# A change to a kernel

A Trainium2 kernel in raw Bass. Each change is traced through the code before it is run; then its result is given, and at the end why.

## The inputs

The reference program's inputs, by name, type and shape:

~~~text
x: float32 [4, 256, 256]
ctx_2048: float32 [4, 256, 256]
g_xattn: float32 [2]
g_ffn: float32 [2]
L0_xattn_w: float32 [256]
L0_xattn_u: float32 [256]
L0_ffn_w_gate: float32 [1024, 256]
L0_ffn_w_up: float32 [1024, 256]
L0_ffn_w_down: float32 [256, 1024]
L1_xattn_Wq: float32 [256, 256]
L1_xattn_Wk: float32 [256, 256]
L1_xattn_Wv: float32 [256, 256]
L1_ffn_gate_w: float32 [64, 256]
L1_ffn_gu_w: float32 [64, 128, 256]
L1_ffn_dp_w: float32 [64, 256, 64]
L1_ffn_sh_gate_w: float32 [64, 256]
L1_ffn_sh_up_w: float32 [64, 256]
L1_ffn_sh_down_w: float32 [256, 64]
L1_ffn_sh_gate1_w: float32 [1, 256]
~~~

## The kernel

This version passes the check below. Parts that the changes do not touch are left out, as marked.

~~~python
from contextlib import ExitStack
import numpy as np
import concourse.bass as bass
from concourse import mybir
F32 = mybir.dt.float32
F16 = mybir.dt.float16
BF16 = mybir.dt.bfloat16
I32 = mybir.dt.int32
ALU = mybir.AluOpType
ACT = mybir.ActivationFunctionType
AX = mybir.AxisListType
P = 128
B, S, D = 4, 256, 256
NT = B * S
TT = NT // P
HT = TT // 2
HALF = NT // 2
DK = D // P
INNER = 1024
KI = INNER // P
HEADS, HD = 32, 8
GROUPS = HEADS // 4
E, EI = 64, 64
# ... lines 24 to 34 left out
ACT_SCALE = 16.0
W_SCALE = 64.0
UNSCALE = 1.0 / (ACT_SCALE * W_SCALE)
ROUTING_SCALE = 2.0 ** -6
DOWN_UNSCALE = 1.0 / (ACT_SCALE * W_SCALE * ROUTING_SCALE * W_SCALE)
def bass_flamingo(nc, x_in, ctxT_in, wkv_in, g_in, ffn_in, proj_in, gate_in, gu_in, dp_in,
                  identf_in, identh_in, routing, out):
    with ExitStack() as stack:
        def sb(name, shape, dt=F32):
            return stack.enter_context(nc.sbuf_tensor(name, shape, dt))
        def sem(name):
            return stack.enter_context(nc.semaphore(name))
        def cut(region, start, words):
            return region[:, start:start + words]
        x = sb("x", [P, TT, D])
# ... lines 50 to 57 left out
        xn = sb("xn", [P, TT, D])
        bn = sb("bn", [P, TT, 6])
        mv = sb("mv", [P, TT, 2])
# ... lines 61 to 68 left out
        vaug = sb("vaug", [P, TT, HEADS, HD + 1])
# ... lines 70 to 82 left out
        PW = 2 * DK * P + D
# ... lines 84 to 88 left out
        wk = {n: cut(regW, 1024 * i, 1024).rearrange("p (b n) -> p b n", b=2) for i, n in enumerate(names)}
        st = {n: cut(regW, 6144 + 1028 * i, 1028).rearrange("p (b s n) -> p b s n", b=2, s=2)
              for i, n in enumerate(["O", "Pn", "Qn"])}
        sgm = cut(regW, 0, 1024).rearrange("p (b n) -> p b n", b=2)
        inter = cut(regW, 1024, 1024).rearrange("p (b n) -> p b n", b=2)
        inH = cut(regW, 2048, 512).bitcast(F16).rearrange("p (b n) -> p b n", b=2)
        inL = cut(regW, 2560, 512).bitcast(F16).rearrange("p (b n) -> p b n", b=2)
        NR = 4
        route = cut(regW, 3072, NR * HALF).rearrange("p (b n) -> p b n", b=NR)
        accS = cut(regW, 5120, DK * HALF).rearrange("p (h t) -> p h t", h=DK)
# ... lines 99 to 105 left out
        mwH = [a[:, 0:PW // 2].bitcast(F16) for a in slots]
        mwL = [a[:, PW // 2:PW].bitcast(F16) for a in slots]
# ... lines 108 to 128 left out
        CH = 2 * S
# ... lines 130 to 135 left out
        amax = sb("amax", [P, TT])
        qs = sb("qs", [P, TT])
        rqs = sb("rqs", [P, TT])
        sgs = sb("sgs", [P, TT])
        sus = sb("sus", [P, TT])
        rhs = sb("rhs", [P, TT])
        tiny = sb("tiny", [P, 8])
        so = sb("so", [P, TT])
# ... lines 144 to 150 left out
        ps = stack.enter_context(nc.psum_tensor("ps", [P, 8 * 512], F32))
        def bank(i, n=1):
            return ps[:, 512 * i:512 * (i + n)]
# ... lines 154 to 160 left out
        ld_route = [sem(f"ld_route{i}") for i in range(NR)]
# ... lines 162 to 207 left out
        kn_ready = sem("kn_ready")
        repH = sem("repH")
        repL = sem("repL")
        rep_turned = sem("rep_turned")
        qk_ready = sem("qk_ready")
        hH_ready = sem("hH_ready")
        hL_ready = sem("hL_ready")
        score_done = sem("score_done")
        prob_ready = sem("prob_ready")
        pv_done = sem("pv_done")
        oT_ready = sem("oT_ready")
        o_turned = sem("o_turned")
        x3_done = sem("x3_done")
        logit_done = sem("logit_done")
        LG_ready = sem("LG_ready")
        ex_ready = sem("ex_ready")
        W_ready = sem("W_ready")
        W_turned = sem("W_turned")
        WT_ready = sem("WT_ready")
        mwH_ready = sem("mwH_ready")
        mwL_ready = sem("mwL_ready")
        egate_done = sem("egate_done")
        eup_done = sem("eup_done")
        esilu_done = sem("esilu_done")
        ea_done = sem("ea_done")
        et_done = sem("et_done")
        inter_ready = sem("inter_ready")
        inH_ready = sem("inH_ready")
        inL_ready = sem("inL_ready")
        edown_done = sem("edown_done")
        acc_read = sem("acc_read")
# ... lines 239 to 244 stand in the diff
        KEPT = NW - 1
        LATER = [SHARED - KEPT + j for j in range(KEPT)] + list(range(SHARED - KEPT))
        CHUNKS = [(p, 0) for p in range(SHARED)] + [(SHARED, 2)] + [(p, 1) for p in LATER]
        NCH = len(CHUNKS)
        ENTRY_PAIR = list(range(PAIRS)) + LATER[KEPT:]
        ENTRIES = len(ENTRY_PAIR)
        ENTRY = list(range(PAIRS)) + [SHARED - KEPT + j for j in range(KEPT)] + list(range(PAIRS, ENTRIES))
        LAST_CHUNK = {ENTRY[c]: c for c in range(NCH)}
        EARLY = 3
        SPLIT_AT = {e: e - EARLY if e < PAIRS else e + 4 for e in range(EARLY, ENTRIES)}
        SPLIT_IN = {c: e for e, c in SPLIT_AT.items() if e >= PAIRS}
        LOAD_IN = {}
        for e in range(NS + EARLY, ENTRIES):
            LOAD_IN[SPLIT_AT[e - NS] + 3] = e
        NORM_TILES = [(0, 4), (0, 4), (0, 2), (4, 8), (2, 4), (0, 2), (4, 8), (2, 4), (4, 6), (6, 8), (4, 6), (6, 8)]
        FORMER = {1: 0, 2: 1, 4: 1, 5: 2, 6: 3, 7: 4, 8: 6, 9: 6, 10: 8, 11: 9}
        STEP_NORMS = (0, 3)
        FFN_NORMS = (1, 6)
        SPLIT_NORMS = (2, 4, 5, 7, 8, 9, 10, 11)
        BITS_FROM = 8
        def normed_rows(q):
            return sum(b - a for i, (a, b) in enumerate(NORM_TILES[:q]) if i not in FFN_NORMS)
        def halves_before(q):
            return DK * SPLIT_NORMS.index(q)
        BITS_RUN = 4
        def row_tile(n):
            return 2 * (n // 4) + n % 2
        def of_keys(n):
            return n % 4 < 2
        NG = B * GROUPS
        NGH = NG // 2
# ... lines 276 to 324 left out
        BESIDE_VECTOR = {
# ... lines 326 to 334 left out
            (5, "C"): [("row_sums", 10), ("row_sums", 11), ("rows", 5), ("norm", 9)],
            (6, "B"): [("split_low", 10)],
            (6, "C"): [("weights_low", 9), ("low_halves", 9, 4)],
            (7, "C"): [("split_low", 11), ("row_sums", 12), ("row_sums", 13), ("weights_low", 10), ("rows", 6)],
# ... lines 339 to 342 left out
            (10, "C"): [("row_sums", 15), ("split_low", 13), ("rows", 7)],
# ... lines 344 to 398 left out
            (13, "B"): [("weighted_values", 19, 7), ("scores", 40, 4)],
            (13, "C"): [("scores", 41, 6)],
            (14, "A"): [("scores", 42, 4)],
            (14, "B"): [("weighted_values", 20, 7), ("scores", 43, 4)],
            (14, "C"): [("scores", 44, 6)],
            (15, "A"): [("scores", 45, 4), ("scores", 46, 6)],
            (15, "C"): [("weighted_values", 21, 5), ("weighted_values", 22, 4)],
            (16, "A"): [("scores", 47, 6), ("turn_rows", 14, 5)],
            (16, "C"): [("weighted_values", 23, 7), ("turn_rows", 15, 6)],
            (17, "A"): [("heads_out", 4, 4), ("heads_out", 5, 6)],
            (17, "B"): [("scores", 48, 4), ("scores", 49, 6)],
            (18, "A"): [("scores", 50, 4), ("scores", 51, 6)],
            (18, "C"): [("weighted_values", 24, 7), ("weighted_values", 25, 6), ("scores", 52, 4)],
            (19, "A"): [("scores", 53, 6)],
            (19, "B"): [("scores", 54, 4)],
            (19, "C"): [("scores", 55, 6)],
            (20, "A"): [("weighted_values", 26, 5), ("weighted_values", 27, 7), ("scores", 56, 4)],
            (20, "B"): [("scores", 57, 6), ("scores", 58, 4)],
            (20, "C"): [("scores", 59, 6)],
            (21, "A"): [("weighted_values", 28, 5), ("weighted_values", 29, 7), ("scores", 60, 4)],
            (21, "B"): [("scores", 61, 6), ("scores", 62, 4)],
            (22, "A"): [("weighted_values", 30, 7), ("scores", 63, 4)],
            (22, "B"): [("turn_norm", 10, 6), ("weighted_values", 31, 5)],
            (22, "C"): [("heads_out", 6, 4), ("heads_out", 7, 6)],
            (24, "A"): [("turn_norm", 11, 4)],
            (25, "A"): [("logits", 1, 7)],
            (26, "C"): [("turn_weights", 1, 7)],
        }
        BY_TANH = tuple(range(11, 23)) + (26,)
        def gate_bank(c):
            return 6 if c > SHARED and (c - SHARED) % 2 else 2
# ... lines 430 to 435 stand in the diff
            sp.dma_start(x[:, 0:HT, :], x_rows[:, 0:HT, :]).then_inc(ld_x[0], 16)
            sp.dma_start(identf[:, :], identf_in).then_inc(ld_const, 16)
            sp.dma_start(wkv[:, :, :], wkv_in).then_inc(ld_const, 16)
            sp.dma_start(gates[:, :], g_in).then_inc(ld_const, 16)
            sp.dma_start(identh[:, :], identh_in).then_inc(ld_const, 16)
            sp.dma_start(ctxT[:, :, :], ctxT_in).then_inc(ld_ctx, 16)
            for i in range(3):
                sp.dma_start(fst[i], ffn_in[:, i, :]).then_inc(ld_ffn[i], 16)
            sp.dma_start(proj[:, :, :], proj_in).then_inc(ld_proj, 16)
            sp.dma_start(gate[:, :, :], gate_in).then_inc(ld_proj, 16)
            sp.dma_start(x[:, HT:TT, :], x_rows[:, HT:TT, :]).then_inc(ld_x[1], 16)
            def load_entry(e):
                if e >= NS:
                    sp.wait_ge(mwH_ready, e - NS + 1)
                    sp.wait_ge(mwL_ready, e - NS + 1)
                p = ENTRY_PAIR[e]
                if p == SHARED:
                    to = mst[:, e % NS, 0:2 * DK * P].rearrange("p (b n) -> p b n", n=P)
                    of = gu_in[:, p, :].rearrange("p (b n) -> p b n", n=P)[:, :, 0:EI]
                    for i in range(2):
                        rows = slice(i * EI, (i + 1) * EI)
                        sp.dma_start(to[:, :, rows], of).then_inc(ld_pair[e % NS], 16)
                        sp.dma_start(mst[rows, e % NS, 2 * DK * P:PW], dp_in[0:EI, p, :]).then_inc(ld_pair[e % NS], 16)
                    return
                sp.dma_start(mst[:, e % NS, 0:2 * DK * P], gu_in[:, p, :]).then_inc(ld_pair[e % NS], 16)
                sp.dma_start(mst[:, e % NS, 2 * DK * P:PW], dp_in[:, p, :]).then_inc(ld_pair[e % NS], 16)
            def store_routing(h):
# ... lines 463 to 471 stand in the diff
                load_entry(e)
            store_routing(0)
            sp.wait_ge(y_turned, TT)
            for c in range(NCH):
                p, h = CHUNKS[c]
                if c in LOAD_IN:
                    load_entry(LOAD_IN[c])
# ... lines 479 to 485 stand in the diff
                    row, half = (E, i) if p == SHARED else (2 * p + i, h)
# ... lines 487 to 494 stand in the diff
            def post(ins):
                done[0] += 1
                ins.then_inc(a_ord, 1)
            def settle():
                act.wait_ge(a_ord, done[0])
            event = [0]
            def first_root(n):
                e = event[0]
                event[0] += 1
                act.wait_ge(var_ready, e + 1)
                post(nc.scalar.activation(lnv[:, 0:n], ve[:, e % 2, 0:n], ACT.Ln))
                settle()
                nc.scalar.activation(root[:, e % 2, 0:n], lnv[:, 0:n], ACT.Exp, scale=-0.5).then_inc(root_ready, 1)
                act.wait_ge(root_ready, e + 1)
            def norm_root(q):
                first_root(NORM_TILES[q][1] - NORM_TILES[q][0])
            def rows_root(r):
                first_root(2 * HEADS)
            def abs_sum(m):
                act.wait_ge(ld_ffn[m], 16)
                nc.scalar.activation(fhp[:, :, :], fst[m].rearrange("p (b n) -> p b n", b=2), ACT.Abs,
                                     accum_out=asum[:, m:m + 1]).then_inc(abs_done, 1)
                act.wait_ge(abs_done, m + 1)
            def to_integers(m):
                act.wait_ge(ws_ready, 1)
                nc.scalar.activation(fst[m], fst[m], ACT.Identity, bias=magic[:, 0:1],
                                     scale=rws[:, m:m + 1]).then_inc(fz_ready, 1)
            def clamp_from_below(m):
                act.wait_ge(fz_ready, m + 1)
                nc.scalar.activation(fw[:, 2048 * m:2048 * (m + 1)], fst[m], ACT.Relu,
                                     bias=magic[:, 2:3]).then_inc(fcut, 1)
            def exponentials(c):
# ... lines 527 to 531 left out
                for i in range(2):
                    act.wait_ge(scan_done, c + 1)
                    if c < 2 or i == 0:
                        for n, sign, b in pairs[i]:
                            post(nc.scalar.activation(wk[n][:, s, :], gap, ACT.Relu, bias=b, scale=sign))
                        settle()
                        for n, sign, b in pairs[i]:
                            nc.scalar.activation(wk[n][:, s, :], wk[n][:, s, :], ACT.Exp, scale=-1.0).then_inc(exp_done, 1)
                    else:
                        act.wait_ge(clamp_done, 2 * (c - 2) + 2)
                        for n, sign, b in pairs[i]:
                            nc.scalar.activation(wk[n][:, s, :], wk[n][:, s, :], ACT.Exp, scale=-sign).then_inc(exp_done, 1)
            def reciprocal_guess(c):
# ... lines 545 to 548 left out
                nc.scalar.activation(wk["A"][:, s, :], wk["A"][:, s, :], ACT.Exp, scale=-1.0).then_inc(recip_ready, 1)
            def project(n, b):
# ... lines 551 to 555 left out
                post(nc.scalar.activation(kc[:, j, :], src[:, 0:D], ACT.Copy, scale=UNSCALE))
                if n >= 2:
                    act.wait_ge(sq_read, n - 1)
                nc.scalar.activation(sq[:, n % 2, :], src[:, 0:D], ACT.Square, scale=UNSCALE).then_inc(sq_ready, 1)
                if of_keys(n):
                    post(nc.scalar.activation(vaug[:, t, :, 0:HD],
                                              src[:, D:2 * D].rearrange("p (h d) -> p h d", h=HEADS),
                                              ACT.Copy, scale=UNSCALE))
# ... lines 564 to 566 left out
            def split(n):
# ... lines 568 to 572 left out
                nc.scalar.copy(dst, src).then_inc(repH, 1)
            def turned_rows(n, b):
# ... lines 575 to 577 left out
                nc.scalar.copy(dst[:, :, t * P:(t + 1) * P],
                               src.bitcast(F16).rearrange("p (g t) -> p g t", g=GROUPS)).then_inc(qk_ready, 1)
            def high_halves(q, b0):
                a, b = NORM_TILES[q]
                act.wait_ge(xn_turned, q + 1)
                for k in range(DK):
                    nc.scalar.copy(hH[:, k, a * P:b * P], bank(b0 + k)[:, 0:(b - a) * P]).then_inc(hH_ready, 1)
            def tokens_to_integers(h):
                for j in range(HT):
                    t = h * HT + j
                    act.wait_ge(qs_ready, h + 1)
                    nc.scalar.activation(xn[:, t, :], xn[:, t, :], ACT.Identity,
                                         bias=magic[:, 0:1], scale=rqs[:, t:t + 1]).then_inc(xz_ready, 1)
# ... lines 591 to 596 left out
            def keys_before_steps(h, b0):
# ... lines 598 to 600 left out
                for k in range(DK):
                    nc.scalar.copy(kT[:, k, :], bank(b0 + k)).then_inc(kT_ready, 1)
            def ffn_silu(t, b0):
# ... lines 604 to 606 left out
                nc.scalar.activation(fsg2[t % 2], bank(b0, 2), ACT.Silu, scale=sgs[:, t:t + 1]).then_inc(silu_done, 1)
            def wide_silu(t, i, b):
# ... lines 609 to 612 left out
                nc.scalar.activation(cut(fsg, 512 * i, 512), bank(b), ACT.Silu,
                                     scale=sgs[:, t:t + 1]).then_inc(wsilu_done, 1)
            def ffn_scale(t):
# ... lines 616 to 618 left out
                nc.scalar.activation(fz, fhp[:, t % 2, :], ACT.Identity, bias=magic[:, 0:1],
                                     scale=rhs[:, t:t + 1]).then_inc(hz_ready, 1)
# ... lines 621 to 628 left out
            def probabilities(u, b0):
# ... lines 630 to 632 left out
                elif u in (2, 3):
                    act.wait_ge(hz_ready, HT)
                elif u >= NE:
                    act.wait_ge(pv_done, (u - NE) // 2 + 1)
                nc.scalar.activation(Ex[u % NE], bank(b0, 2).rearrange("p (j n) -> p j n", j=2),
                                     ACT.Exp, scale=float(HD) ** -0.5).then_inc(prob_ready, 1)
            def weights_high(e):
                if e == 0:
                    act.wait_ge(y_turned, TT)
                act.wait_ge(ld_pair[e % NS], 32 * (e // NS + 1 + (e % NS == SHARED % NS and e >= SHARED)))
                if e >= NW:
                    act.wait_ge(edown_done, LAST_CHUNK[e - NW] + 1)
                nc.scalar.activation(mwH[e % NW], mst[:, e % NS, :], ACT.Copy, scale=W_SCALE).then_inc(mwH_ready, 1)
            def exp_logits(h):
# ... lines 647 to 649 left out
                nc.scalar.activation(ez[:, :], LG[:, :, E], ACT.Exp, scale=-1.0).then_inc(ex_ready, 1)
            def turned_weights(h, b):
# ... lines 652 to 654 left out
                nc.scalar.activation(WT[0:E + 1, :], bank(b)[0:E + 1, :], ACT.Copy,
                                     scale=ROUTING_SCALE).then_inc(WT_ready, 1)
# ... lines 657 to 663 left out
            def table_silu():
                nc.scalar.preload_act_table(ACT.Silu)
            def high_context():
                act.wait_ge(const_set, 1)
                act.wait_ge(ld_ctx, 16)
                nc.scalar.activation(ctxH[:, :, :], ctxT[:, :, :], ACT.Copy, scale=ACT_SCALE).then_inc(splitH, 1)
            def high_projections():
                act.wait_ge(ld_proj, 32)
                nc.scalar.activation(projH[:, :, :], proj[:, :, :], ACT.Copy, scale=W_SCALE).then_inc(splitH, 1)
                nc.scalar.activation(gateH[:, :, :], gate[:, :, :], ACT.Copy, scale=W_SCALE).then_inc(splitH, 1)
# ... lines 674 to 788 left out
            wide_silu(4, 1, 6)
            def beside(c, place):
                for name, *at in BESIDE_SCALAR.get((c, place), ()):
                    if name == "exp_logits":
                        exp_logits(*at)
                    elif name == "ffn_scale":
                        ffn_scale(*at)
                    elif name == "ffn_turned":
                        ffn_turned(*at)
                    elif name == "high_halves":
                        high_halves(*at)
                    elif name == "probabilities":
                        probabilities(*at)
                    elif name == "project":
                        project(*at)
                    elif name == "split":
                        split(*at)
                    elif name == "table_exp_tanh":
                        table_exp_tanh(*at)
                    elif name == "table_silu":
                        table_silu(*at)
                    elif name == "turned_rows":
                        turned_rows(*at)
                    elif name == "turned_weights":
                        turned_weights(*at)
                    elif name == "weights_high":
                        weights_high(*at)
                    elif name == "wide_silu":
                        wide_silu(*at)
            def fetch_sums(h):
                if h == 0:
                    act.wait_ge(edown_done, FIRST_DONE + 1)
# ... lines 821 to 834 stand in the diff
                    nc.scalar.activation(sgm[:, c % 2, :], bank(gate_bank(c)), ACT.Silu,
                                         scale=UNSCALE).then_inc(esilu_done, 1)
# ... lines 837 to 842 stand in the diff
                if c < NCH:
                    experts_silu(c)
                beside(c, "A")
                if c >= 1:
                    experts_high(c - 1)
                beside(c, "B")
                if c in SPLIT_IN:
                    weights_high(SPLIT_IN[c])
                if c == FIRST_DONE + 2:
                    fetch_sums(0)
            fetch_sums(1)
        @block.vector
        def _(dve):
            done = [0]
            def post(ins):
                done[0] += 1
                ins.then_inc(v_ord, 1)
            def settle():
                dve.wait_ge(v_ord, done[0])
            def link(ins):
                post(ins)
                settle()
            V = nc.vector
            begun, ended = [0], [0]
            def root_begin(src, n, mul, eps):
                e = begun[0]
                begun[0] += 1
                V.tensor_scalar(ve[:, e % 2, 0:n], src, mul, eps, ALU.mult, ALU.add).then_inc(var_ready, 1)
            def root_end(n, gain):
                e = ended[0]
                ended[0] += 1
                v, r = ve[:, e % 2, 0:n], root[:, e % 2, 0:n]
# ... lines 875 to 900 left out
            def norm(q):
# ... lines 902 to 909 left out
                for t in range(a, b):
                    ins = V.tensor_scalar(xn[:, t, :], x[:, t, :], mv[:, t, 0:1], rstd[:, t - a:t - a + 1],
                                          ALU.subtract, ALU.mult)
# ... lines 913 to 921 left out
            def running_max(c):
# ... lines 923 to 926 left out
                wb = wkv[:, 0, s:s + 1].broadcast_to([P, S])
                for b in range(2):
                    post(V.tensor_tensor_scan(Z["O"][:, b, 1:S + 1], wb, k[:, b, :], NEG, ALU.add, ALU.max))
                settle()
                V.tensor_tensor(W["GAP"], Z["O"][:, :, 0:S], k, ALU.subtract).then_inc(scan_done, 1)
# ... lines 932 to 937 left out
            def sums_a(c):
# ... lines 939 to 941 left out
                for b in range(2):
                    post(V.tensor_tensor_scan(Z["Qn"][:, b, 1:S + 1], W["A2"][:, b, :], W["E2"][:, b, :], 0.0, ALU.mult, ALU.add))
                settle()
            def sums_b(c):
                s, k, v, W, Z = chunk(c)
                for b in range(2):
                    post(V.tensor_tensor_scan(Z["Pn"][:, b, 1:S + 1], W["A2"][:, b, :], W["EV"][:, b, :], 0.0, ALU.mult, ALU.add))
                settle()
                dve.wait_ge(exp_done, 4 * c + 4)
                post(V.tensor_tensor(W["EV"], W["A"], Z["Qn"][:, :, 0:S], ALU.mult))
                post(V.tensor_tensor(W["GAP"], W["A"], Z["Pn"][:, :, 0:S], ALU.mult))
# ... lines 953 to 1005 left out
            def rows(r):
                rows_begin(r)
                rows_end(r)
            def split_low(n):
# ... lines 1010 to 1013 left out
                V.tensor_tensor(lo, src, hi, ALU.subtract).then_inc(repL, 1)
# ... lines 1015 to 1022 left out
            def low_halves(q, b0):
                a, b = NORM_TILES[q]
                for k in range(DK):
                    dve.wait_ge(hH_ready, halves_before(q) + k + 1)
                    V.tensor_tensor(hL[:, k, a * P:b * P], bank(b0 + k)[:, 0:(b - a) * P], hH[:, k, a * P:b * P],
                                    ALU.subtract).then_inc(hL_ready, 1)
# ... lines 1029 to 1035 left out
            def token_scales(h):
                settle()
                hs = slice(h * HT, (h + 1) * HT)
# ... lines 1039 to 1076 left out
            def heads_sum(n, b):
# ... lines 1078 to 1080 left out
                V.tensor_copy(oT[:, (n // GROUPS) % 2, n % GROUPS, :], bank(b)[:, 0:S]).then_inc(oT_ready, 1)
# ... lines 1082 to 1089 left out
            def logits(h, b):
                src = bank(b)
                dve.wait_ge(logit_done, h + 1)
                link(V.tensor_scalar(LG[:, :, 0:E + 1], src.rearrange("p (t e) -> p t e", t=HT)[:, :, 0:E + 1], UNSCALE,
# ... lines 1094 to 1114 left out
            def weights_low(e):
                dve.wait_ge(mwH_ready, e + 1)
                V.scalar_tensor_tensor(mwL[e % NW], mst[:, e % NS, :], W_SCALE, mwH[e % NW],
                                       ALU.mult, ALU.subtract).then_inc(mwL_ready, 1)
            def low_part(i):
                lo, hi, src, scale = ((ctxL, ctxH, ctxT, ACT_SCALE), (projL, projH, proj, W_SCALE),
# ... lines 1121 to 1124 left out
                V.scalar_tensor_tensor(lo[:, :, :], src[:, :, :], scale, hi[:, :, :], ALU.mult,
                                       ALU.subtract).then_inc(splitL, 1)
# ... lines 1127 to 1254 left out
            rows(4)
# ... lines 1256 to 1266 left out
            low_halves(7, 2)
            logits(0, 1)
            weights_low(4)
            weigh(0)
            wide_inner(4, 0, 5)
            wide_inner(4, 1, 7)
            def beside(c, place):
                for name, *at in BESIDE_VECTOR.get((c, place), ()):
                    if name == "ffn_residual":
                        ffn_residual(*at)
                    elif name == "heads_out":
                        heads_out(*at)
                    elif name == "heads_sum":
                        heads_sum(*at)
                    elif name == "logits":
                        logits(*at)
                    elif name == "low_halves":
                        low_halves(*at)
                    elif name == "norm":
                        norm(*at)
                    elif name == "row_sums":
                        row_sums(*at)
                    elif name == "rows":
                        rows(*at)
                    elif name == "split_low":
                        split_low(*at)
                    elif name == "stats":
                        stats(*at)
                    elif name == "weigh":
                        weigh(*at)
                    elif name == "weights_low":
                        weights_low(*at)
# ... lines 1299 to 1332 stand in the diff
                    V.scalar_tensor_tensor(x[:, t, :], bank(OUT_BANK[t // 2])[:, (t % 2) * D:(t % 2 + 1) * D], tgd[:, 0:1],
                                           x[:, t, :], ALU.mult, ALU.add).then_inc(out_ready, 1)
            for c in range(NCH + 1):
                if c < NCH:
                    experts_product(c)
                beside(c, "A")
                if c >= 1:
                    experts_low(c - 1)
                beside(c, "B")
                if c < NCH:
                    experts_weighted(c)
                beside(c, "C")
                if c in SPLIT_IN:
                    weights_low(SPLIT_IN[c])
                if c == FIRST_DONE + 3:
                    experts_residual(0)
            fetch_sums(1)
            experts_residual(1)
        @block.tensor
        def _(pe):
            T = nc.tensor
            reader = {}
            def take(b, sem_value):
                if b in reader:
                    pe.wait_ge(*reader[b])
                reader[b] = sem_value
            def turn_norm(q, b0):
                a, b = NORM_TILES[q]
                if q == 0:
                    pe.wait_ge(ld_const, 64)
                for k in range(DK):
                    if q in FFN_NORMS:
                        take(b0 + k, (xq_ready, DK * FFN_NORMS.index(q) + k + 1))
                    elif q in STEP_NORMS:
# ... lines 1367 to 1369 left out
                for t in range(a, b):
# ... lines 1371 to 1374 left out
                    for k in range(DK):
                        mm = T.transpose(bank(b0 + k)[:, (t - a) * P:(t - a + 1) * P], xn[:, t, k * P:(k + 1) * P], identf[:, :])
                mm.then_inc(xn_turned, 1)
            def three_pass(out_ap, wH, wL, aH, aL):
                n = 0
                for k in range(DK):
                    for w, a in ((wH, aH), (wH, aL), (wL, aH)):
                        mm = T.matmul(out_ap, w(k), a(k), start=(n == 0), stop=(n == 3 * DK - 1))
                        n += 1
                return mm
            def project(n, b):
                t = row_tile(n)
                take(b, (proj_read, n + 1))
                if of_keys(n):
                    pe.wait_ge(splitL, 2)
                    H, L, cols, width = ctxH, ctxL, slice(D, 3 * D), 2 * D
                else:
                    pe.wait_ge(hL_ready, halves_before((2, 4, 8, 9)[t // 2]) + DK)
                    H, L, cols, width = hH, hL, slice(0, D), D
                three_pass(bank(b)[:, 0:width],
                           lambda k: H[:, k, t * P:(t + 1) * P], lambda k: L[:, k, t * P:(t + 1) * P],
                           lambda k: projH[:, k, cols], lambda k: projL[:, k, cols]).then_inc(proj_done, 1)
            def turn_rows(n, b):
                take(b, (qk_ready, n + 1))
                pe.wait_ge(repL, n + 1)
                for g in range(GROUPS):
                    mm = T.transpose(bank(b).bitcast(F16)[:, g * P:(g + 1) * P],
                                     rep[:, n % 2, 4 * g:4 * g + 4, :, :], identh[:, :])
                mm.then_inc(rep_turned, 1)
            def turn_y(h, b0):
# ... lines 1405 to 1407 left out
                for j in range(HT):
                    for k in range(DK):
                        mm = T.transpose(bank(b0 + j // 2)[:, (j % 2) * D + k * P:(j % 2) * D + (k + 1) * P],
                                         YN[:, k, j * P:(j + 1) * P], identf[:, :])
                    mm.then_inc(y_turned, 1)
            def widen(t, w, b, n):
                j = t % HT
                for k in range(DK):
                    mm = T.matmul(bank(b), xq[:, k, j * P:(j + 1) * P],
                                  w[:, k, n * 512:(n + 1) * 512], start=(k == 0), stop=(k == DK - 1))
                return mm
            def gate_product(t, b0):
                pe.wait_ge(fw_ready, 1)
                pe.wait_ge(xq_ready, DK)
                for n in range(2):
                    take(b0 + n, (silu_done, t + 1))
                    mm = widen(t, fwg, b0 + n, n)
                mm.then_inc(gate_done, 1)
            def up_product(t, b0):
                pe.wait_ge(fw_ready, 2)
                pe.wait_ge(xq_ready, DK)
                for n in range(2):
                    take(b0 + n, (hp_done, t + 1))
                    mm = widen(t, fwu, b0 + n, n)
                mm.then_inc(up_done, 1)
# ... lines 1433 to 1440 left out
            def turn_hidden(t, b0):
# ... lines 1442 to 1444 left out
                for k in range(KI):
                    mm = T.transpose(bank(b0 + k // 4)[:, (k % 4) * P:(k % 4 + 1) * P], fz[:, k * P:(k + 1) * P], identf[:, :])
                mm.then_inc(hz_turned, 1)
            def narrow(t, b):
# ... lines 1449 to 1451 left out
                for k in range(KI):
                    mm = T.matmul(bank(b)[:, 0:D], hq[:, t % 2, k, :], fwd[:, k, :], start=(k == 0), stop=(k == KI - 1))
                mm.then_inc(down_done, 1)
            def scores(u, b0):
# ... lines 1456 to 1459 left out
                for mt in range(2):
                    for jj in range(2):
                        r = 32 * (2 * jp + jj)
                        mm = T.matmul(bank(b0 + jj)[:, mt * S:(mt + 1) * S],
                                      KT[r:r + 32, g, b * S + mt * P:b * S + (mt + 1) * P],
                                      QT[r:r + 32, g, (b % 2) * S:(b % 2 + 1) * S], start=True, stop=True)
                mm.then_inc(score_done, 1)
            def weighted_values(n, bk):
# ... lines 1468 to 1470 left out
                for mt in range(2):
                    for j in range(4):
                        u = 2 * n + j // 2
                        mm = T.matmul(bank(bk)[32 * j:32 * j + HD + 1, 0:S], vaug[:, 2 * b + mt, 4 * g + j, :],
                                      Ex[u % NE][:, j % 2, mt * S:(mt + 1) * S], start=(mt == 0), stop=(mt == 1),
                                      skip_group_check=True)
                mm.then_inc(pv_done, 1)
            def heads_out(t, b0):
# ... lines 1479 to 1481 left out
                for g in range(GROUPS):
                    mm = T.transpose(bank(b0 + g // 4)[:, (g % 4) * P:(g % 4 + 1) * P],
                                     oT[:, (t // 2) % 2, g, (t % 2) * P:(t % 2 + 1) * P], identf[:, :])
                mm.then_inc(o_turned, 1)
            def logits(h, b):
                take(b, (LG_ready, h + 1))
                pe.wait_ge(hL_ready, halves_before((7, 11)[h]) + DK)
                for j in range(HT):
                    t = h * HT + j
                    n = 0
                    for k in range(DK):
                        for a in (hH, hL):
                            for w in (gateH, gateL):
                                mm = T.matmul(bank(b)[:, j * P:j * P + E + 1], a[:, k, t * P:(t + 1) * P], w[:, k, :],
                                              start=(n == 0), stop=(n == 4 * DK - 1))
                                n += 1
                mm.then_inc(logit_done, 1)
            def turn_weights(h, b):
                take(b, (WT_ready, h + 1))
                pe.wait_ge(W_ready, h + 1)
                for j in range(HT):
                    mm = T.transpose(bank(b)[0:E + 1, j * P:(j + 1) * P], Wf[:, j, :], identf[:, :])
                mm.then_inc(W_turned, 1)
            def sum_weights():
# ... lines 1506 to 1508 left out
                T.matmul(bank(7)[:, 0:3], ones, asum[:, 0:3], start=True, stop=True).then_inc(abs_summed, 1)
# ... lines 1510 to 1609 left out
            def beside(c, place):
                for name, *at in BESIDE_PRODUCTS.get((c, place), ()):
                    if name == "heads_out":
                        heads_out(*at)
                    elif name == "logits":
                        logits(*at)
                    elif name == "narrow":
                        narrow(*at)
                    elif name == "project":
                        project(*at)
                    elif name == "scores":
                        scores(*at)
                    elif name == "turn_hidden":
                        turn_hidden(*at)
                    elif name == "turn_norm":
                        turn_norm(*at)
                    elif name == "turn_rows":
                        turn_rows(*at)
                    elif name == "turn_weights":
                        turn_weights(*at)
                    elif name == "weighted_values":
                        weighted_values(*at)
                    elif name == "wide_products":
                        wide_products(*at)
            def experts_in(c, i):
                p, h = CHUNKS[c]
                s = ENTRY[c] % NW
                b = gate_bank(c) + i
                take(b, (esilu_done, c + 1) if i == 0 and c not in BY_TANH else (et_done, c + 1))
# ... lines 1639 to 1642 left out
                if p == SHARED:
                    shared_in(bank(b), s, i).then_inc((egate_done, eup_done)[i], 1)
                    return
                at = lambda k: slice((i * DK + k) * P, (i * DK + k + 1) * P)
                three_pass(bank(b), lambda k: mwH[s][:, at(k)], lambda k: mwL[s][:, at(k)],
                           lambda k: hH[:, k, h * HALF:(h + 1) * HALF],
                           lambda k: hL[:, k, h * HALF:(h + 1) * HALF]).then_inc((egate_done, eup_done)[i], 1)
            def shared_in(dst, s, i):
                n = 0
                for k in range(DK):
                    for w, a in ((mwH, hH), (mwH, hL), (mwL, hH)):
                        for half in range(2):
                            rows = slice(half * EI, (half + 1) * EI)
                            col = (i * DK + k) * P + half * EI
                            mm = T.matmul(dst[rows, :], w[s][:, col:col + EI], a[:, k, half * HALF:(half + 1) * HALF],
                                          start=(n == 0), stop=(n == 3 * DK - 1), skip_group_check=True)
                        n += 1
                return mm
            def shared_out(c, s):
                for k in range(DK):
                    at = slice(2 * DK * P + k * P, 2 * DK * P + (k + 1) * P)
                    for n, (w, a) in enumerate(((mwH, inH), (mwH, inL), (mwL, inH))):
                        for half in range(2):
                            rows = slice(half * EI, (half + 1) * EI)
                            mm = T.matmul(bank(ACC[half] + k), w[s][rows, at], a[rows, c % 2, :],
                                          start=(half == 1 and n == 0), stop=(half == 0 and n == 2),
                                          skip_group_check=True)
                mm.then_inc(edown_done, 1)
            def experts_out(c):
                p, h = CHUNKS[c]
                s = ENTRY[c] % NW
                if c == 0:
                    for k in range(DK):
                        take(ACC[0] + k, (acc_read, DK))
# ... lines 1677 to 1682 stand in the diff
                    return
                for k in range(DK):
# ... lines 1685 to 1700 stand in the diff
                    mm.then_inc(acc_turned, 1)
            for c in range(NCH + 2):
                if c < NCH:
                    experts_in(c, 0)
                beside(c, "A")
                if c < NCH:
                    experts_in(c, 1)
                beside(c, "B")
                if c >= 2:
                    experts_out(c - 2)
                beside(c, "C")
                if c == FIRST_DONE + 3:
                    turn_sums(0)
            turn_sums(1)
def kernel(x, ctx_2048, g_xattn, g_ffn, L0_xattn_w, L0_xattn_u, L0_ffn_w_gate, L0_ffn_w_up, L0_ffn_w_down,
           L1_xattn_Wq, L1_xattn_Wk, L1_xattn_Wv, L1_ffn_gate_w, L1_ffn_gu_w, L1_ffn_dp_w,
           L1_ffn_sh_gate_w, L1_ffn_sh_up_w, L1_ffn_sh_down_w, L1_ffn_sh_gate1_w):
    import concourse.bacc as _bacc
    from concourse.bass_utils import run_bass_kernel_spmd as _run
    A = np.asarray
    def rows(a):
        a = A(a)
        return a.reshape(-1, P, a.shape[-1]).transpose(1, 0, 2)
    x = A(x)
    g_x, g_f = A(g_xattn), A(g_ffn)
    gains = np.broadcast_to(np.stack([g_x[0], g_f[0], g_x[1], g_f[1]]), (P, 4))
    ffn = np.stack([rows(A(w).T).reshape(P, -1) for w in (L0_ffn_w_gate, L0_ffn_w_up, L0_ffn_w_down)], 1)
    kv = np.concatenate([A(L1_xattn_Wk), A(L1_xattn_Wv)], 0)
    proj = np.concatenate([rows(A(L1_xattn_Wq).T), rows(kv[0::2].T), rows(kv[1::2].T)], 2)
    gate = rows(np.concatenate([A(L1_ffn_gate_w), A(L1_ffn_sh_gate1_w)], 0).T)
    shared_gu = np.concatenate([A(L1_ffn_sh_gate_w), A(L1_ffn_sh_up_w)], 0)[None]
# ... lines 1732 to 1737 left out
    arrays = {
        "x": x.reshape(NT, D),
        "ctxT": rows(A(ctx_2048).reshape(NT, D).T),
        "wkv": np.stack([A(L0_xattn_w).reshape(DK, P).T, A(L0_xattn_u).reshape(DK, P).T], 1),
# ... lines 1742 to 1757 left out
    return r.results[0]["out_0_dram"].reshape(B, S, D)
~~~

## The check

Each version is built for the chip and then run in the instruction-level simulator with its race detector on. The run must end, and the outputs must be finite and agree with the reference within bounds. A version can fail by a data race, a semaphore race, a deadlock, NaN or inf, wrong values, a read of memory that it has not written, or a refusal by the build. The simulator fills memory that was never written with NaN and refuses most reads of bytes that still belong to an earlier tile. The race detector takes semaphore waits and drains, with what follows from them, as order. Queue order serves between TensorE's matmuls and transposes, except in the row-tile case below; on another engine it does not order a compute instruction's write after an earlier compute instruction's read, whatever the distance. It also counts as data races, when nothing orders them, two engines on one PSUM bank and 32-partition quadrant, reads included; two matmuls from different row tiles of one tiling mode into one bank and quadrant; and two Pool instructions in which different Q7 cores both read or both write the same 16 partitions, the cores being counted from each operand's start partition. A wait on an engine's compute instruction covers its earlier compute instructions. Most reads of SBUF or PSUM bytes last written under another tensor's name are refused, padding included.

## Change 1, to the kernel above

~~~diff
--- before.py
+++ after.py
@@ -239,6 +239,12 @@
         acc_read_v = sem("acc_read_v")
         acc_turned = sem("acc_turned")
         out_ready = sem("out_ready")
+        last_silu = sem("last_silu")
+        last_product = sem("last_product")
+        last_weighted = sem("last_weighted")
+        last_high = sem("last_high")
+        last_low = sem("last_low")
+        last_down = sem("last_down")
         out_done = sem("out_done")
         x_rows = x_in.rearrange("(t p) d -> p t d", p=P)
         out_rows = out.rearrange("(t p) d -> p t d", p=P)
@@ -430,6 +436,8 @@
         ACC = (0, 4)
         OUT_BANK = (0, 1, 2, 3)
         FIRST_DONE = SHARED
+        LAST = NCH - 1
+        PIECES = (slice(0, S), slice(S, 2 * S))
         block = stack.enter_context(nc.Block())
         @block.sync
         def _(sp):
@@ -463,9 +471,9 @@
                 sp.wait_ge(WT_ready, h + 1)
                 sp.dma_start(routing[:, h * HALF:(h + 1) * HALF], WT[0:E + 1, :]).then_inc(WT_stored, 16)
                 sp.wait_ge(WT_stored, 16 * (h + 1))
-            def store_out(h):
-                sp.wait_ge(out_ready, HT * (h + 1))
-                sp.dma_start(out_rows[:, HT * h:HT * (h + 1), :], x[:, HT * h:HT * (h + 1), :]).then_inc(out_done, 16)
+            def store_out(a, b):
+                sp.wait_ge(out_ready, b)
+                sp.dma_start(out_rows[:, a:b, :], x[:, a:b, :]).then_inc(out_done, 16)
             sp.wait_ge(splitH, 3)
             sp.wait_ge(splitL, 3)
             for e in range(NS + EARLY):
@@ -479,7 +487,7 @@
                 if c == SHARED - 1:
                     store_routing(1)
                 if c == FIRST_DONE + 9:
-                    store_out(0)
+                    store_out(0, HT)
                 if c >= NR:
                     sp.wait_ge(inter_ready, c - NR + 1)
                 for i in range(2):
@@ -487,8 +495,9 @@
                     sp.dma_start(route[i * EI:(i + 1) * EI, c % NR, :],
                                  routing[row:row + 1, half * HALF:(half + 1) * HALF].broadcast_to([EI, HALF])
                                  ).then_inc(ld_route[c % NR], 16)
-            store_out(1)
-            sp.wait_ge(out_done, 32)
+            store_out(HT, HT + 2)
+            store_out(HT + 2, TT)
+            sp.wait_ge(out_done, 48)
         @block.scalar
         def _(act):
             done = [0]
@@ -821,14 +830,20 @@
                     for k in range(DK):
                         nc.scalar.copy(accS[:, k, :], bank(ACC[0] + k)).then_inc(acc_read, 1)
                 else:
+                    act.wait_ge(acc_turned, HT)
+                    act.wait_ge(last_down, 1)
+                    nc.scalar.copy(accS[:, 0, PIECES[0]], bank(ACC[1])[:, PIECES[0]]).then_inc(acc_read, 1)
                     act.wait_ge(edown_done, NCH)
-                    act.wait_ge(acc_turned, HT)
-                    nc.scalar.copy(accS[:, 0, :], bank(ACC[1])).then_inc(acc_read, 1)
+                    nc.scalar.copy(accS[:, 0, PIECES[1]], bank(ACC[1])[:, PIECES[1]]).then_inc(acc_read, 1)
             def experts_silu(c):
                 act.wait_ge(egate_done, c + 1)
                 if c >= 2:
                     act.wait_ge(inter_ready, c - 1)
-                if c in BY_TANH:
+                if c == LAST:
+                    for cols, told in zip(PIECES, (last_silu, esilu_done)):
+                        nc.scalar.activation(sgm[:, c % 2, cols], bank(gate_bank(c))[:, cols], ACT.Silu,
+                                             scale=UNSCALE).then_inc(told, 1)
+                elif c in BY_TANH:
                     nc.scalar.activation(sgm[:, c % 2, :], bank(gate_bank(c)), ACT.Tanh,
                                          scale=0.5 * UNSCALE).then_inc(esilu_done, 1)
                 else:
@@ -837,6 +852,12 @@
             def experts_high(d):
                 if d >= 2:
                     act.wait_ge(edown_done, d - 1)
+                if d == LAST:
+                    act.wait_ge(last_weighted, 1)
+                    nc.scalar.copy(inH[:, d % 2, PIECES[0]], inter[:, d % 2, PIECES[0]]).then_inc(last_high, 1)
+                    act.wait_ge(inter_ready, d + 1)
+                    nc.scalar.copy(inH[:, d % 2, PIECES[1]], inter[:, d % 2, PIECES[1]]).then_inc(inH_ready, 1)
+                    return
                 act.wait_ge(inter_ready, d + 1)
                 nc.scalar.copy(inH[:, d % 2, :], inter[:, d % 2, :]).then_inc(inH_ready, 1)
             for c in range(NCH + 1):
@@ -1299,34 +1320,60 @@
                     elif name == "wide_inner":
                         wide_inner(*at)
             def experts_low(d):
-                dve.wait_ge(inH_ready, d + 1)
                 if d >= 2:
                     dve.wait_ge(edown_done, d - 1)
+                if d == LAST:
+                    dve.wait_ge(last_high, 1)
+                    V.tensor_tensor(inL[:, d % 2, PIECES[0]], inter[:, d % 2, PIECES[0]], inH[:, d % 2, PIECES[0]],
+                                    ALU.subtract).then_inc(last_low, 1)
+                    dve.wait_ge(inH_ready, d + 1)
+                    V.tensor_tensor(inL[:, d % 2, PIECES[1]], inter[:, d % 2, PIECES[1]], inH[:, d % 2, PIECES[1]],
+                                    ALU.subtract).then_inc(inL_ready, 1)
+                    return
+                dve.wait_ge(inH_ready, d + 1)
                 V.tensor_tensor(inL[:, d % 2, :], inter[:, d % 2, :], inH[:, d % 2, :], ALU.subtract).then_inc(inL_ready, 1)
             def experts_product(c):
+                rows = sgm[:, c % 2, :]
+                if c == LAST:
+                    dve.wait_ge(eup_done, c + 1)
+                    up = bank(gate_bank(c) + 1)
+                    dve.wait_ge(last_silu, 1)
+                    V.tensor_tensor(rows[:, PIECES[0]], up[:, PIECES[0]], rows[:, PIECES[0]], ALU.mult).then_inc(last_product, 1)
+                    dve.wait_ge(esilu_done, c + 1)
+                    V.tensor_tensor(rows[:, PIECES[1]], up[:, PIECES[1]], rows[:, PIECES[1]], ALU.mult).then_inc(et_done, 1)
+                    return
                 dve.wait_ge(esilu_done, c + 1)
-                rows = sgm[:, c % 2, :]
                 if c in BY_TANH:
                     V.scalar_tensor_tensor(rows, rows, 1.0, bank(gate_bank(c)), ALU.add, ALU.mult).then_inc(ea_done, 1)
                     dve.wait_ge(ea_done, 1 + BY_TANH.index(c))
                 dve.wait_ge(eup_done, c + 1)
                 V.tensor_tensor(rows, bank(gate_bank(c) + 1), rows, ALU.mult).then_inc(et_done, 1)
             def experts_weighted(c):
-                dve.wait_ge(et_done, c + 1)
+                if c != LAST:
+                    dve.wait_ge(et_done, c + 1)
                 dve.wait_ge(ld_route[c % NR], 32 * (c // NR + 1))
                 if c >= 2:
                     dve.wait_ge(inL_ready, c - 1)
                     dve.wait_ge(inH_ready, c - 1)
                 rows = inter[:, c % 2, :]
-                if c in BY_TANH:
+                if c == LAST:
+                    dve.wait_ge(last_product, 1)
+                    V.tensor_tensor(rows[:, PIECES[0]], route[:, c % NR, PIECES[0]], sgm[:, c % 2, PIECES[0]],
+                                    ALU.mult).then_inc(last_weighted, 1)
+                    dve.wait_ge(et_done, c + 1)
+                    V.tensor_tensor(rows[:, PIECES[1]], route[:, c % NR, PIECES[1]], sgm[:, c % 2, PIECES[1]],
+                                    ALU.mult).then_inc(inter_ready, 1)
+                elif c in BY_TANH:
                     V.scalar_tensor_tensor(rows, sgm[:, c % 2, :], 0.5 * UNSCALE, route[:, c % NR, :], ALU.mult,
                                            ALU.mult).then_inc(inter_ready, 1)
                 else:
                     V.tensor_tensor(rows, route[:, c % NR, :], sgm[:, c % 2, :], ALU.mult).then_inc(inter_ready, 1)
             def fetch_sums(h):
+                dve.wait_ge(acc_turned, HT)
+                dve.wait_ge(last_down, 1)
+                V.tensor_copy(accS[:, 1, PIECES[0]], bank(ACC[1] + 1)[:, PIECES[0]]).then_inc(acc_read_v, 1)
                 dve.wait_ge(edown_done, NCH)
-                dve.wait_ge(acc_turned, HT)
-                V.tensor_copy(accS[:, 1, :], bank(ACC[1] + 1)).then_inc(acc_read_v, 1)
+                V.tensor_copy(accS[:, 1, PIECES[1]], bank(ACC[1] + 1)[:, PIECES[1]]).then_inc(acc_read_v, 1)
             def experts_residual(h):
                 for t in range(HT * h, HT * (h + 1)):
                     dve.wait_ge(acc_turned, (t | 1) + 1)
@@ -1677,6 +1724,9 @@
                 if c == SHARED:
                     take(ACC[1], (acc_read, DK + 1))
                     take(ACC[1] + 1, (acc_read_v, 1))
+                if c == LAST:
+                    pieces_out(c, s)
+                    return
                 pe.wait_ge(inL_ready, c + 1)
                 if p == SHARED:
                     shared_out(c, s)
@@ -1685,16 +1735,27 @@
                     at = slice(2 * DK * P + k * P, 2 * DK * P + (k + 1) * P)
                     for n, (w, a) in enumerate(((mwH, inH), (mwH, inL), (mwL, inH))):
                         mm = T.matmul(bank(ACC[h] + k), w[s][:, at], a[:, c % 2, :], start=(c == 0 and n == 0),
-                                      stop=(c == NCH - 1 and n == 2), skip_group_check=True)
+                                      stop=False, skip_group_check=True)
                 mm.then_inc(edown_done, 1)
+            def pieces_out(c, s):
+                for cols, ready, told in zip(PIECES, ((last_low, 1), (inL_ready, c + 1)), (last_down, edown_done)):
+                    pe.wait_ge(*ready)
+                    for k in range(DK):
+                        at = slice(2 * DK * P + k * P, 2 * DK * P + (k + 1) * P)
+                        for n, (w, a) in enumerate(((mwH, inH), (mwH, inL), (mwL, inH))):
+                            mm = T.matmul(bank(ACC[1] + k)[:, cols], w[s][:, at], a[:, c % 2, cols], start=False,
+                                          stop=(n == 2), skip_group_check=True)
+                    mm.then_inc(told, 1)
             def turn_sums(h):
                 for i in range(2):
                     take(OUT_BANK[2 * h + i], (out_ready, HT * (h + 1)))
-                pe.wait_ge(acc_read, DK + h)
-                if h == 1:
-                    pe.wait_ge(acc_read_v, 1)
+                if h == 0:
+                    pe.wait_ge(acc_read, DK)
                 for j in range(HT):
                     t = HT * h + j
+                    if h == 1:
+                        pe.wait_ge(acc_read, DK + 1 + j // 2)
+                        pe.wait_ge(acc_read_v, 1 + j // 2)
                     for k in range(DK):
                         mm = T.transpose(bank(OUT_BANK[t // 2])[:, (t % 2) * D + k * P:(t % 2) * D + (k + 1) * P],
                                          accS[:, k, j * P:(j + 1) * P], identf[:, :])
~~~

### Trace

1. The diff, hunk by hunk.
- Six new semaphores: `last_silu`, `last_product`, `last_weighted`, `last_high`, `last_low`, `last_down`.
- `LAST = NCH - 1`; `PIECES` are columns 0:256 and 256:512, since S = 256 and HALF = 512.
- `store_out(a, b)` waits `out_ready >= b`; the calls are (0,4), (4,6), (6,8); the final wait is `out_done` 48.
- ScalarE `fetch_sums(1)`: two copies out of bank `ACC[1]` = 4 into `accS[:, 0]`, gated by `last_down` and `edown_done`.
- ScalarE `experts_silu` and `experts_high` for LAST: two pieces each (gate bank, `sgm`, `inter`, `inH`).
- VectorE `experts_low`, `experts_product`, `experts_weighted` for LAST: two pieces each.
- VectorE `fetch_sums`: two copies out of bank 5 into `accS[:, 1]`.
- TensorE: `pieces_out` for LAST into banks 4 and 5; `stop=False` in the ordinary path; `turn_sums(1)` waits per pair of tiles.

2. Stores. With HT = 4 and TT = 8, `store_out(0, 4)` waits `out_ready` 4 as before. `store_out(4, 6)` waits 6 and `store_out(6, 8)` waits 8. VectorE alone increments `out_ready`, once per tile in order 0..7, so value 6 covers the writes of `x[:, 4]` and `x[:, 5]`. Three DMAs of 16 give 48, and the only wait on `out_done` is the full total. Closed by `sp.wait_ge(out_done, 48)`.

3. Counts. Each split function still increments the old semaphore once for LAST, on the second piece, so `esilu_done`, `et_done`, `inter_ready`, `inH_ready`, `inL_ready` and `edown_done` each end at NCH. Each new semaphore gets one increment and is waited on at 1. `acc_read` now ends at DK + 2 = 4 and `acc_read_v` at 2. The values of SHARED and NW stand in lines left out, so NCH stays a symbol here.

4. Gate and up banks for LAST. ScalarE waits `egate_done >= c + 1`, then reads both pieces of `bank(gate_bank(c))`. VectorE waits `eup_done >= c + 1`, then reads `bank(gate_bank(c) + 1)`. In the LAST branch VectorE never reads the gate bank, so the two engines sit on different banks (2 and 3, or 6 and 7). LAST takes the Silu branch on ScalarE and the plain product and weighting on VectorE, both tested before `BY_TANH`, so the arithmetic agrees between the engines. The overwrite of `sgm[:, c % 2]` still follows `act.wait_ge(inter_ready, c - 1)`.

5. The SBUF chain for piece 0. Silu posts `last_silu`; the product waits on it and posts `last_product`; the weighting waits `ld_route`, `inL_ready`/`inH_ready >= c - 1` and `last_product`, and posts `last_weighted`. The high copy waits `edown_done >= d - 1` and `last_weighted`, and posts `last_high`; the low subtract waits `last_high` and posts `last_low`. Is the read of `inter` in the low subtract ordered after its VectorE write? It is, through `last_weighted` and then `last_high`. TensorE waits `last_low`, which follows `last_high`, so both `inH` and `inL` piece 0 are written. Piece 1 runs the same chain on the old semaphores at c + 1. The pieces touch disjoint SBUF columns.

6. Deadlock in that chain? VectorE trip c = LAST: product, `experts_low(LAST - 1)`, weighted. ScalarE trip LAST: silu, `experts_high(LAST - 1)`, which needs `inter_ready >= LAST`, posted in VectorE's earlier trip. Trip NCH: ScalarE `experts_high(LAST)` needs `last_weighted` and `inter_ready >= NCH`, both posted in VectorE trip LAST. VectorE `experts_low(LAST)` then needs ScalarE's two copies. TensorE reaches `pieces_out` at trip c = NCH + 1 and waits only on VectorE. No wait points backwards.

7. Accumulation values in `pieces_out`. LAST is the final entry of `[(p, 1) for p in LATER]`, so h = 1 and the banks are 4 and 5, as `ACC[1] + k` says. All matmuls have `start=False`. The group in banks 4 and 5 was opened by `start=(half == 1 and n == 0)` in `shared_out`, over 64-row contraction into full banks, so the written-bits are set on all 512 columns and each 256-column matmul adds. The Trainium skill, PSUM — Partial Sum Buffer, states that the last-matmul flag has no observable effect, so the moved `stop` changes no sums. Operands are F16 slices at element 0 or 256, outputs fp32 [128, 256] within one bank.

8. PSUM access in the tail. TensorE issues, for piece 0, three matmuls into bank 4 columns 0:256 and three into bank 5, the last with `then_inc(last_down, 1)`. It then does `pe.wait_ge(inL_ready, c + 1)` and issues six matmuls into columns 256:512 of the same banks 4 and 5, on all 128 partitions, the last incrementing `edown_done` to NCH.
ScalarE does `act.wait_ge(acc_turned, HT)`, `act.wait_ge(last_down, 1)` and copies `bank(ACC[1])[:, PIECES[0]]`. VectorE does the same waits and copies `bank(ACC[1] + 1)[:, PIECES[0]]`.
Question: is the piece 0 read ordered against the piece 1 matmuls in either direction?
- Read after those matmuls would need `edown_done >= NCH`. That wait stands after the first copy on both engines, so it guards only the second copy.
- Matmuls after the read would need a TensorE wait on `acc_read >= 3` or `acc_read_v >= 1` before piece 1. The only wait there is `inL_ready >= NCH`, posted by `experts_low(LAST)`, which precedes `fetch_sums(1)` on VectorE and follows only `experts_high(LAST)` on ScalarE, also before `fetch_sums(1)`.
- `take(ACC[1], (acc_read, DK + 1))` at c == SHARED only records the reader for a later `take`; `pieces_out` calls no `take`.
The bytes are disjoint, but the check counts two engines on one bank and quadrant, and the Trainium skill, PSUM — Partial Sum Buffer, states that disjoint columns of one bank and quadrant still collide. So ScalarE's read of bank 4 and VectorE's read of bank 5 are each unordered against TensorE's piece 1 writes, in all four quadrants. This is a bank conflict in the semaphore structure itself, whatever the timing.

9. `turn_sums(1)`. For j = 0, 1 it waits `acc_read >= 3` and `acc_read_v >= 1` and reads `accS[:, k, 0:256]`; for j = 2, 3 it waits 4 and 2 and reads columns 256:512. The counts match step 3. The overwrite of `accS` follows `acc_turned >= HT`, kept first on both engines. It writes banks 2 and 3; the takes wait for the former readers, among them `et_done` or `esilu_done`, and those sit on the second piece, which covers the first on the same engine. `experts_residual(1)` waits `acc_turned >= (t | 1) + 1`, that is 6, 6, 8, 8, so bank 2 is read after both its tiles are written and bank 3 likewise. Nothing open here.

10. Weighing. Steps 2 to 7 and 9 close on printed waits, and no operand gives the build a reason to refuse. Step 8 stays open: the first copies in both `fetch_sums(1)` share banks 4 and 5 with the piece 1 matmuls of `pieces_out`, and no semaphore orders them on any schedule. The run should reach the tail and the race detector should report a PSUM bank conflict there.

Verdict before the run: it fails with a data race (chance of passing: 4 in 100).

### Result

The version failed with a data race.

~~~text
PsumBankConflict: PSUM bank conflict (core 0): DVE READ(ps) and the earlier PE WRITE(ps) both use PSUM bank 5, partitions 0-31, and nothing orders them: the earlier instruction is PE instruction #2347 and engine DVE is only synchronized with PE instructions through #2341.
Prior Instruction I-7000 :  PE Matmult out=[dt.float32@ps_set+2816:[[4096, 128], [1, 256]]] in=[dt.float16@regW_set+4352:[[18456, 128], [1, 256]], dt.float16@regW_set+16768:[[18456, 128], [1, 128]]] start_tensor_calc=False stop_tensor_calc=True tile_size=(128, 128) tile_position=(0, 0)  update:S[edown_done]++1
Current Instruction I-3736 : DVE TensorCopy wait:S[last_down]>=1 out=[dt.float32@regW_set+5632:[[9228, 128], [1, 256]]] in=[dt.float32@ps_set+2560:[[4096, 128], [1, 256]]]  update:S[acc_read_v]++1
  Fi
~~~

## Trying a fix

Step 8 found this fault. The earlier PE Matmult #2347 is the last piece 1 product in bank 5, update edown_done; the current DVE TensorCopy, waiting only last_down, is covered through #2341. ScalarE's bank 4 copy has the same gap, so both banks need TensorE waits.

~~~diff
--- before.py
+++ after.py
@@ -1741,4 +1741,7 @@
                 for cols, ready, told in zip(PIECES, ((last_low, 1), (inL_ready, c + 1)), (last_down, edown_done)):
                     pe.wait_ge(*ready)
+                    if cols == PIECES[1]:
+                        pe.wait_ge(acc_read, DK + 1)
+                        pe.wait_ge(acc_read_v, 1)
                     for k in range(DK):
                         at = slice(2 * DK * P + k * P, 2 * DK * P + (k + 1) * P)
~~~

Piece 1 now follows the first copies from banks 4 and 5, and the second copies still wait for edown_done, so both banks alternate in order. The first copies need only last_down and the first half's acc_turned, both posted before the new waits, so no cycle appears. Later increments of acc_read and acc_read_v follow edown_done, hence these waits. A fault hidden behind the first report remains the main risk. Chance of passing: 91 in 100.

The patched version passed the check.

The run confirms that piece 1 after both first copies satisfies the check; nothing ran on a chip. The patch cures the fault but gives up the overlap of piece 1's matmuls with those copies. Bank 4's matmuls also wait for VectorE's bank 5 read, which a wait per bank would avoid. "need only last_down and the first half's acc_turned" is too narrow: in queue order the copies also follow `experts_high(LAST)` and `experts_low(LAST)`, which wait for nothing that piece 1 posts.

## Why change 1 failed

The deciding rule stands in the check and in the Trainium skill, PSUM — Partial Sum Buffer: two engines on one bank and quadrant collide even at disjoint columns. By that page a chip raises a collision error and the reader can get wrong data when the two overlap in time. Before the change, `edown_done >= NCH` stood ahead of each whole copy and protected it.

The trace in hindsight. Step 8 decided it, and it holds. The ScalarE read of bank 4, the trace's second fault, is not reported; the patched version closes it through the TensorE wait on `acc_read`, beside the one on `acc_read_v`. Step 3 left NCH symbolic because SHARED and NW are not printed, and step 7's h = 1 assumes `LATER` is not empty. Step 7's "element 0 or 256" fits only the `inH` and `inL` operands; the weight slices `at` start at element 512 or 640. Step 8's "only records" is too narrow, since a `take` first waits for the bank's former reader, but that wait comes before the tail and orders nothing there. The patched version keeps the stores, the split SBUF chain, the moved `stop` and the per-pair waits of `turn_sums(1)`; its pass raises nothing against those hunks in the simulator.

To carry over. When a matmul output is split by columns so that a reader can start early, check whether the pieces share a PSUM bank and quadrant. If they do, the first read must wait for the last matmul into that bank and quadrant, or the later matmuls there must wait for the read.
